# Eight-head attention layer: two of the four score-bank mask products are issued one TensorE step earlier, and the wait that frees the shared projection bank moves with them

A Trainium2 kernel in raw Bass, reviewed for correctness before it was run.

## The reference

~~~python
import numpy as np
import jax
import jax.numpy as jnp
def _softmax(x, axis=-1):
    return jax.nn.softmax(x, axis=axis)
def _gelu(x):
    return jax.nn.gelu(x, approximate=True)
def _silu(x):
    return jax.nn.silu(x)
def _sigmoid(x):
    return jax.nn.sigmoid(x)
def _layernorm(x, axis=-1, eps=1e-05):
    m = jnp.mean(x, axis=axis, keepdims=True)
    v = jnp.var(x, axis=axis, keepdims=True)
    return (x - m) / jnp.sqrt(v + eps)
def _scatter_add(tgt, idx, src, axis=0):
    return tgt.at[idx].add(src)
def _segment_sum(src, seg, n):
    return jax.ops.segment_sum(src, seg, n)
kernel_name = 'mk_adj_preln_d4_adj_r2_1e66c8'
def setup_inputs(seed: int=0):
    np.random.seed(seed)
    _w = jnp.asarray
    def _rec_inputs():
        import jax
        import jax.numpy as jnp
        _gk = jax.random.key(seed)
        x = -7.109e-05 + 0.9999 * jax.random.normal(jax.random.fold_in(_gk, 1), (128, 64, 256), jnp.float32)
        _a = jax.random.bernoulli(jax.random.fold_in(_gk, 2), 0.0625, (128, 64, 64))
        adj = _a
        return (x, adj)
    x, adj = _rec_inputs()
    def _L0_gnn_setup():
        import jax, jax.numpy as jnp
        import numpy as np
        B, S, D, H = (1024, 64, 256, 8)
        HD = D // H
        SCALE = float(1.0 / np.sqrt(HD))
        def _static_masks():
            sq = np.arange(64)
            r = sq // 8
            f = sq % 8
            ri, rj = (r[:, None], r[None, :])
            fi, fj = (f[:, None], f[None, :])
            dr = np.abs(ri - rj)
            df = np.abs(fi - fj)
            eye = np.eye(64, dtype=bool)
            file_m = fi == fj
            rank_m = ri == rj
            diag_m = ri - fi == rj - fj
            adiag_m = ri + fi == rj + fj
            knight_m = (dr == 2) & (df == 1) | (dr == 1) & (df == 2) | eye
            king_m = (dr <= 1) & (df <= 1)
            return np.stack([file_m, rank_m, diag_m, adiag_m, knight_m, king_m])
        STATIC = jnp.asarray(_static_masks())
        EYE = jnp.eye(S, dtype=bool)
        key = jax.random.key(seed)
        ks = jax.random.split(key, 7)
        x = jax.random.normal(ks[0], (B, S, D), jnp.float32)
        ray_mask = jax.random.bernoulli(ks[1], 0.15, (B, S, S))
        attack_mask = jax.random.bernoulli(ks[2], 0.1, (B, S, S))
        s = 1.0 / np.sqrt(D)
        def lin(k):
            k1, k2 = jax.random.split(k)
            W = jax.random.uniform(k1, (D, D), jnp.float32, -s, s)
            b = jax.random.uniform(k2, (D,), jnp.float32, -s, s)
            return (W, b)
        Wq, bq = lin(ks[3])
        Wk, bk = lin(ks[4])
        Wv, bv = lin(ks[5])
        Wo, bo = lin(ks[6])
        return dict(x=x, ray_mask=ray_mask, attack_mask=attack_mask, Wq=Wq, bq=bq, Wk=Wk, bk=bk, Wv=Wv, bv=bv, Wo=Wo, bo=bo)
    _L0_gnn_all = _L0_gnn_setup()
    _L0_gnn_in = {k: v for k, v in _L0_gnn_all.items() if k in ('Wq', 'bq', 'Wk', 'bk', 'Wv', 'bv', 'Wo', 'bo')}
    del _L0_gnn_all
    def _L1_gnn_setup():
        import jax, jax.numpy as jnp
        import numpy as np
        QUERY_DIM = 256
        HEADS = 4
        DIM_HEAD = 64
        INNER = HEADS * DIM_HEAD
        B, N = (4, 1024)
        key = jax.random.key(seed)
        ks = jax.random.split(key, 6)
        s = 1.0 / np.sqrt(QUERY_DIM)
        x = jax.random.normal(ks[0], (B, N, QUERY_DIM), dtype=jnp.float32)
        adjacency_mask = jax.random.randint(ks[1], (B, N, N), 0, 2) > 0
        Wq = jax.random.normal(ks[2], (QUERY_DIM, INNER), dtype=jnp.float32) * s
        Wk = jax.random.normal(ks[3], (QUERY_DIM, INNER), dtype=jnp.float32) * s
        Wv = jax.random.normal(ks[4], (QUERY_DIM, INNER), dtype=jnp.float32) * s
        Wo = jax.random.normal(ks[5], (INNER, QUERY_DIM), dtype=jnp.float32) * (1.0 / np.sqrt(INNER))
        bo = jnp.zeros((QUERY_DIM,), dtype=jnp.float32)
        return {'x': x, 'adjacency_mask': adjacency_mask, 'Wq': Wq, 'Wk': Wk, 'Wv': Wv, 'Wo': Wo, 'bo': bo}
    _L1_gnn_all = _L1_gnn_setup()
    _L1_gnn_in = {k: v for k, v in _L1_gnn_all.items() if k in ('Wq', 'Wk', 'Wv', 'Wo', 'bo')}
    del _L1_gnn_all
    def _L2_gnn_setup():
        import jax, jax.numpy as jnp
        import numpy as np
        B, N, IN, OUT, H = (16, 512, 256, 256, 4)
        key = jax.random.key(seed)
        ks = jax.random.split(key, 10)
        s = 0.03
        return {'h': jax.random.normal(ks[0], (B, N, IN), jnp.float32), 'adj': jax.random.randint(ks[1], (B, N, N), 0, 2) > 0, 'W': jax.random.normal(ks[2], (H, OUT, IN), jnp.float32) * s, 'bW': jax.random.normal(ks[3], (H, OUT), jnp.float32) * s, 'attn': jax.random.normal(ks[4], (H, OUT, OUT), jnp.float32) * s, 'A_w': jax.random.normal(ks[5], (OUT, OUT * H), jnp.float32) * s, 'fc_w': jax.random.normal(ks[6], (OUT, IN), jnp.float32) * s, 'g1_w': jax.random.normal(ks[7], (OUT, OUT), jnp.float32) * s, 'g2_w': jax.random.normal(ks[8], (OUT, OUT), jnp.float32) * s, 'gbias': jax.random.normal(ks[9], (OUT,), jnp.float32) * s}
    _L2_gnn_all = _L2_gnn_setup()
    _L2_gnn_in = {k: v for k, v in _L2_gnn_all.items() if k in ('W', 'bW', 'attn', 'A_w', 'fc_w', 'g1_w', 'g2_w', 'gbias')}
    del _L2_gnn_all
    def _L3_gnn_setup():
        import jax, jax.numpy as jnp
        import numpy as np
        HEAD_NUM = 8
        THRESHOLD = 0.1
        NEG = -10000000000.0
        COS_EPS = 1e-08
        B, S, D = (8, 512, 256)
        D_OUT = 256
        key = jax.random.key(seed)
        ks = jax.random.split(key, 12)
        embs = jax.random.normal(ks[0], (B, S, D), dtype=jnp.float32)
        lengths = jax.random.randint(ks[1], (B,), S // 2, S + 1)
        pad = jnp.arange(S)[None, :] >= lengths[:, None]
        score_mask = pad[:, :, None] | pad[:, None, :]
        sc = 1.0 / np.sqrt(D)
        mk = lambda k, shp: jax.random.normal(k, shp, dtype=jnp.float32) * sc
        return {'embs': embs, 'score_mask': score_mask, 'map_w': mk(ks[2], (D, D)), 'map_b': jnp.zeros((D,), jnp.float32), 'q_w': mk(ks[3], (D, D)), 'q_b': jnp.zeros((D,), jnp.float32), 'k_w': mk(ks[4], (D, D)), 'k_b': jnp.zeros((D,), jnp.float32), 'gcn_map_w': mk(ks[5], (D_OUT, D)), 'gcn_map_b': jnp.zeros((D_OUT,), jnp.float32), 'gcn_W': jax.random.normal(ks[6], (D_OUT // HEAD_NUM, D_OUT // HEAD_NUM), dtype=jnp.float32) * (1.0 / np.sqrt(D_OUT // HEAD_NUM))}
    _L3_gnn_all = _L3_gnn_setup()
    _L3_gnn_in = {k: v for k, v in _L3_gnn_all.items() if k in ('map_w', 'map_b', 'q_w', 'q_b', 'k_w', 'k_b', 'gcn_map_w', 'gcn_map_b', 'gcn_W')}
    del _L3_gnn_all
    return {'x': x, 'adj': adj, 'L0_gnn_Wq': _L0_gnn_in['Wq'], 'L0_gnn_bq': _L0_gnn_in['bq'], 'L0_gnn_Wk': _L0_gnn_in['Wk'], 'L0_gnn_bk': _L0_gnn_in['bk'], 'L0_gnn_Wv': _L0_gnn_in['Wv'], 'L0_gnn_bv': _L0_gnn_in['bv'], 'L0_gnn_Wo': _L0_gnn_in['Wo'], 'L0_gnn_bo': _L0_gnn_in['bo'], 'L1_gnn_Wq': _L1_gnn_in['Wq'], 'L1_gnn_Wk': _L1_gnn_in['Wk'], 'L1_gnn_Wv': _L1_gnn_in['Wv'], 'L1_gnn_Wo': _L1_gnn_in['Wo'], 'L1_gnn_bo': _L1_gnn_in['bo'], 'L2_gnn_W': _L2_gnn_in['W'], 'L2_gnn_bW': _L2_gnn_in['bW'], 'L2_gnn_attn': _L2_gnn_in['attn'], 'L2_gnn_A_w': _L2_gnn_in['A_w'], 'L2_gnn_fc_w': _L2_gnn_in['fc_w'], 'L2_gnn_g1_w': _L2_gnn_in['g1_w'], 'L2_gnn_g2_w': _L2_gnn_in['g2_w'], 'L2_gnn_gbias': _L2_gnn_in['gbias'], 'L3_gnn_map_w': _L3_gnn_in['map_w'], 'L3_gnn_map_b': _L3_gnn_in['map_b'], 'L3_gnn_q_w': _L3_gnn_in['q_w'], 'L3_gnn_q_b': _L3_gnn_in['q_b'], 'L3_gnn_k_w': _L3_gnn_in['k_w'], 'L3_gnn_k_b': _L3_gnn_in['k_b'], 'L3_gnn_gcn_map_w': _L3_gnn_in['gcn_map_w'], 'L3_gnn_gcn_map_b': _L3_gnn_in['gcn_map_b'], 'L3_gnn_gcn_W': _L3_gnn_in['gcn_W']}
def reference(x, adj, L0_gnn_Wq, L0_gnn_bq, L0_gnn_Wk, L0_gnn_bk, L0_gnn_Wv, L0_gnn_bv, L0_gnn_Wo, L0_gnn_bo, L1_gnn_Wq, L1_gnn_Wk, L1_gnn_Wv, L1_gnn_Wo, L1_gnn_bo, L2_gnn_W, L2_gnn_bW, L2_gnn_attn, L2_gnn_A_w, L2_gnn_fc_w, L2_gnn_g1_w, L2_gnn_g2_w, L2_gnn_gbias, L3_gnn_map_w, L3_gnn_map_b, L3_gnn_q_w, L3_gnn_q_b, L3_gnn_k_w, L3_gnn_k_b, L3_gnn_gcn_map_w, L3_gnn_gcn_map_b, L3_gnn_gcn_W):
    import jax
    import jax.numpy as jnp
    def _L0_gnn_ref(x, ray_mask, attack_mask, Wq, bq, Wk, bk, Wv, bv, Wo, bo):
        import jax, jax.numpy as jnp
        import numpy as np
        B, S, D, H = (1024, 64, 256, 8)
        HD = D // H
        SCALE = float(1.0 / np.sqrt(HD))
        def _static_masks():
            sq = np.arange(64)
            r = sq // 8
            f = sq % 8
            ri, rj = (r[:, None], r[None, :])
            fi, fj = (f[:, None], f[None, :])
            dr = np.abs(ri - rj)
            df = np.abs(fi - fj)
            eye = np.eye(64, dtype=bool)
            file_m = fi == fj
            rank_m = ri == rj
            diag_m = ri - fi == rj - fj
            adiag_m = ri + fi == rj + fj
            knight_m = (dr == 2) & (df == 1) | (dr == 1) & (df == 2) | eye
            king_m = (dr <= 1) & (df <= 1)
            return np.stack([file_m, rank_m, diag_m, adiag_m, knight_m, king_m])
        STATIC = jnp.asarray(_static_masks())
        EYE = jnp.eye(S, dtype=bool)
        Bn = x.shape[0]
        def split_heads(t):
            return t.reshape(Bn, S, H, HD).transpose(0, 2, 1, 3)
        q = split_heads(x @ Wq.T + bq)
        k = split_heads(x @ Wk.T + bk)
        v = split_heads(x @ Wv.T + bv)
        scores = jnp.einsum('bhsd,bhtd->bhst', q, k) * SCALE
        mask = jnp.concatenate([jnp.broadcast_to(STATIC[None], (Bn, 6, S, S)), (ray_mask | EYE)[:, None], (attack_mask | EYE)[:, None]], axis=1)
        scores = jnp.where(mask, scores, jnp.float32(-1000000000.0))
        attn = jax.nn.softmax(scores, axis=-1)
        out = jnp.einsum('bhst,bhtd->bhsd', attn, v)
        out = out.transpose(0, 2, 1, 3).reshape(Bn, S, D)
        return out @ Wo.T + bo
    def _L1_gnn_ref(x, adjacency_mask, Wq, Wk, Wv, Wo, bo):
        import jax, jax.numpy as jnp
        import numpy as np
        QUERY_DIM = 256
        HEADS = 4
        DIM_HEAD = 64
        INNER = HEADS * DIM_HEAD
        B, N = (4, 1024)
        scale = DIM_HEAD ** (-0.5)
        def split_heads(t):
            b, n, _ = t.shape
            return t.reshape(b, n, HEADS, DIM_HEAD).transpose(0, 2, 1, 3)
        q = split_heads(x @ Wq)
        k = split_heads(x @ Wk)
        v = split_heads(x @ Wv)
        sim = jnp.einsum('bhid,bhjd->bhij', q, k) * scale
        neg = -jnp.finfo(sim.dtype).max
        sim = jnp.where(adjacency_mask[:, None, :, :], sim, neg)
        attn = jax.nn.softmax(sim, axis=-1)
        out = jnp.einsum('bhij,bhjd->bhid', attn, v)
        out = out.transpose(0, 2, 1, 3).reshape(x.shape[0], x.shape[1], INNER)
        return out @ Wo + bo
    def _L2_gnn_ref(h, adj, W, bW, attn, A_w, fc_w, g1_w, g2_w, gbias):
        import jax, jax.numpy as jnp
        import numpy as np
        B, N, IN, OUT, H = (16, 512, 256, 256, 4)
        Wh = jnp.einsum('bni,hoi->bhno', h, W) + bW[None, :, None, :]
        e = jnp.einsum('bhno,hop->bhnp', Wh, attn)
        scores = jnp.einsum('bhnp,bhmp->bhnm', e, Wh)
        A_mat = jnp.tanh(jnp.where(adj[:, None, :, :], scores, 0.0))
        hp = jax.nn.relu(jnp.einsum('bhnm,bhmo->bhno', A_mat, Wh))
        cat = jnp.transpose(hp, (0, 2, 1, 3)).reshape(hp.shape[0], hp.shape[2], -1)
        ha = cat @ A_w.T
        hf = h @ fc_w.T
        coeff = jax.nn.sigmoid(hf @ g1_w.T + ha @ g2_w.T + gbias)
        return hf * coeff + ha * (1.0 - coeff)
    def _L3_gnn_ref(embs, score_mask, map_w, map_b, q_w, q_b, k_w, k_b, gcn_map_w, gcn_map_b, gcn_W):
        import jax, jax.numpy as jnp
        import numpy as np
        HEAD_NUM = 8
        THRESHOLD = 0.1
        NEG = -10000000000.0
        COS_EPS = 1e-08
        B, S, D = (8, 512, 256)
        D_OUT = 256
        b, s, d = embs.shape
        h, dk = (HEAD_NUM, d // HEAD_NUM)
        sm = score_mask[:, None, :, :]
        keep = (~sm[..., 0:1]).astype(embs.dtype)
        m = embs @ map_w.T + map_b
        sem = m.reshape(b, s, h, dk).transpose(0, 2, 1, 3)
        norm = jnp.maximum(jnp.linalg.norm(sem, axis=-1, keepdims=True), COS_EPS)
        n = sem / norm
        cos = jnp.einsum('bhsd,bhtd->bhst', n, n)
        cos = cos * (~sm).astype(cos.dtype)
        cos_adj = (cos > THRESHOLD).astype(embs.dtype)
        q = (m @ q_w.T + q_b).reshape(b, s, h, dk).transpose(0, 2, 1, 3)
        k = (m @ k_w.T + k_b).reshape(b, s, h, dk).transpose(0, 2, 1, 3)
        scores = jnp.einsum('bhsd,bhtd->bhst', q, k) / jnp.sqrt(jnp.asarray(dk, embs.dtype))
        scores = jnp.where(sm, NEG, scores)
        p_attn = jax.nn.softmax(scores, axis=-1) * keep
        adj = cos_adj * p_attn
        hk = gcn_map_w.shape[0] // h
        sem_h = (embs @ gcn_map_w.T + gcn_map_b).reshape(b, s, h, hk).transpose(2, 0, 1, 3)
        adj_h = adj.transpose(1, 0, 2, 3)
        Ax = jnp.einsum('hbst,hbtd->hbsd', adj_h, sem_h)
        AxW = Ax @ gcn_W.T
        denom = adj_h.sum(-1, keepdims=True) + 1.0
        out = jax.nn.relu(AxW / denom)
        out = out.transpose(1, 2, 0, 3).reshape(b, s, h * hk)
        return out
    h = jnp.maximum(_layernorm(x, axis=-1), 0.0)
    x = x + _L0_gnn_ref(h, adj, adj, L0_gnn_Wq, L0_gnn_bq, L0_gnn_Wk, L0_gnn_bk, L0_gnn_Wv, L0_gnn_bv, L0_gnn_Wo, L0_gnn_bo)
    h = jnp.maximum(_layernorm(x, axis=-1), 0.0)
    x = x + _L1_gnn_ref(h, adj, L1_gnn_Wq, L1_gnn_Wk, L1_gnn_Wv, L1_gnn_Wo, L1_gnn_bo)
    h = jnp.maximum(_layernorm(x, axis=-1), 0.0)
    x = x + _L2_gnn_ref(h, adj, L2_gnn_W, L2_gnn_bW, L2_gnn_attn, L2_gnn_A_w, L2_gnn_fc_w, L2_gnn_g1_w, L2_gnn_g2_w, L2_gnn_gbias)
    h = jnp.maximum(_layernorm(x, axis=-1), 0.0)
    x = x + _L3_gnn_ref(h, adj, L3_gnn_map_w, L3_gnn_map_b, L3_gnn_q_w, L3_gnn_q_b, L3_gnn_k_w, L3_gnn_k_b, L3_gnn_gcn_map_w, L3_gnn_gcn_map_b, L3_gnn_gcn_W)
    return x
_drawn_inputs = setup_inputs
def setup_inputs(seed=0):
    import zlib
    import numpy as np
    out = dict(_drawn_inputs(seed))
    spreads = {'L1_gnn_bo': (0.0, 0.1),
     'L3_gnn_map_b': (0.0, 0.8),
     'L3_gnn_q_b': (0.0, 0.8),
     'L3_gnn_k_b': (0.0, 0.8),
     'L3_gnn_gcn_map_b': (0.0, 0.292)}
    factors = {'L0_gnn_Wq': 5.791,
     'L0_gnn_bq': 8.0,
     'L0_gnn_Wk': 5.698,
     'L0_gnn_bk': 8.0,
     'L0_gnn_bv': 2.733,
     'L2_gnn_g1_w': 3.398,
     'L2_gnn_g2_w': 3.06,
     'L2_gnn_gbias': 8.0,
     'L3_gnn_map_w': 5.15,
     'L3_gnn_q_w': 6.148,
     'L3_gnn_k_w': 6.115}
    for name, (base, spread) in spreads.items():
        noise = np.random.default_rng([zlib.crc32(name.encode()), seed]).standard_normal(out[name].shape)
        drawn = base * np.exp(spread * noise) if base else spread * noise
        out[name] = jnp.asarray(drawn.astype(out[name].dtype))
    for name, factor in factors.items():
        out[name] = (out[name] * factor).astype(out[name].dtype)
    return out
~~~

## The kernel before

This version passed the check below.

Parts that the change does not touch are left out, as marked.

~~~python
from contextlib import ExitStack
import math
import numpy as np
import concourse.bass as bass
from concourse import mybir
ALU = mybir.AluOpType
ACT = mybir.ActivationFunctionType
AX = mybir.AxisListType
F32 = mybir.dt.float32
F32R = mybir.dt.float32r
BF16 = mybir.dt.bfloat16
U8 = mybir.dt.uint8
P = 128
S = 64
D = 256
KC = D // P
PAIRS = 2
TOK = PAIRS * P
NB = TOK // S
BANK = 512
WARM = 10
MASKED = float(2.0 ** 100)
LN_EPS = 1e-5
LINE = 256
BASE = 160
ROWS = BASE % LINE
HELD_BY_ROWS = (BASE + 64) % LINE
MOVED_BY_ROWS = (BASE + 192) % LINE
HELD, MOVED = 0, 192
GROUPS = 32
AHEAD = 2
def tile(ctx, nc, name, shape, dtype=F32, at=HELD):
    n = math.prod(shape[1:])
    if n < P:
        return ctx.enter_context(nc.sbuf_tensor(name, shape, dtype))
    pad = at // mybir.dt.size(dtype)
    flat = ctx.enter_context(nc.sbuf_tensor(name, [shape[0], pad + n], dtype, align_bytes=LINE))[:, pad:pad + n]
# ... lines 38 to 91 left out
class Core:
    def __init__(self, nc, ctx, groups):
# ... lines 94 to 97 left out
        self.ps = ctx.enter_context(nc.psum_tensor("banks", [P, 8, BANK], F32))
        self.x_res = tile(ctx, nc, "x_res", [P, 2, PAIRS, D], F32)
        self.y = tile(ctx, nc, "y", [P, 2, PAIRS, D], F32)
    def named_signal(self, name, per_group=1):
        if name not in self.signals:
            self.signals[name] = Signal(self.ctx.enter_context(self.nc.semaphore(name)), per_group)
        assert self.signals[name].per_group == per_group, name
        return self.signals[name]
    def named_dma_signal(self, name):
        if name not in self.dma_signals:
            self.dma_signals[name] = [Signal(self.ctx.enter_context(self.nc.semaphore(f"{name}_{i}")), 8)
                                      for i in range(2)]
        return self.dma_signals[name]
    def once(self, name):
        if name not in self.counters:
            self.counters[name] = Once(self.ctx.enter_context(self.nc.semaphore(name)))
# ... lines 114 to 249 left out
class EarlyLoads:
    FIRST, LAST = 2, 5
# ... lines 252 to 261 left out
def attention_layer(core, ln, tag, x_dram, y_dram, adj, matrices, biases, heads, static_mask, weights, loaded_early,
                    early, products=None):
    nc, ps, groups = core.nc, core.ps, core.groups
    HD = D // heads
    HPC = P // HD
    NT = HPC // 2
    ROWS_OF_TILE = PAIRS * KC * 2
    BLOCKS = PAIRS * 2
    direct = heads == 8
    VW = HD if direct else HD + 1
    SCALE = float(HD) ** -0.5
    bq, bk, bv, bo = biases
    ctx = ExitStack()
    with ctx:
# ... lines 276 to 283 left out
        k = sb("k", [P, 2, KC, TOK], F32, MOVED)
        v = sb("v", [P, 2, PAIRS, 2, HPC, VW], F32, HELD if direct else MOVED)
        shifted = sb("shifted", [P, 2, NT, ROWS_OF_TILE, S])
        prob = sb("prob", [P, 2, NT, ROWS_OF_TILE, S])
        smax = sb("smax", [P, 2, NT, ROWS_OF_TILE])
        probT = sb("probT", [P, 2, NT, BLOCKS, P], F32, MOVED if direct else HELD)
        rz = sb("rz", [P, 2, NT, ROWS_OF_TILE])
        if direct:
            z = sb("z", [P, 2, NT, ROWS_OF_TILE])
            weighted = sb("weighted", [P, 2, NT, ROWS_OF_TILE, S])
            oT = sb("oT", [P, 2, KC, TOK])
        else:
# ... lines 296 to 303 left out
        allowed_ready = s("allowed_ready")
        mask_ready = s("mask_ready")
        q_in_psum, k_in_psum, v_in_psum = s("q_in_psum"), s("k_in_psum"), s("v_in_psum")
        q_ready = s("q_ready")
        k_ready = s("k_bd_act_ready")
        v_act_ready, v_dve_ready = s("v_act_ready"), s("v_dve_ready")
        sfx = f"_of_{NT}"
        scores_in_psum = s("scores_in_psum" + sfx, NT)
        smax_ready = s("smax_ready" + sfx, NT)
        shifted_ready = s("shifted_ready" + sfx, NT)
        prob_ready = s("prob_ready" + sfx, NT)
        probT_in_psum = s("probT_in_psum" + sfx, NT)
        probT_ready = s("probT_ready" + sfx, NT)
        o_in_psum, rz_ready, o_ready = s("o_in_psum"), s("rz_ready" + sfx, NT), s("o_ready")
        if direct:
            z_ready, weighted_ready = s("z_ready", NT), s("weighted_ready", NT)
        oT_in_psum, oT_hi_ready, oT_lo_ready = s("oT_in_psum"), s("oT_hi_ready"), s("oT_lo_ready")
        proj_in_psum, x_bo_ready, y_ready = s("proj_in_psum"), s("x_bo_ready"), s("y_ready")
        used = ln.used + ["x_res_loaded", "adj_loaded", "y_stored", "mask_ready", "q_in_psum",
                          "k_in_psum", "v_in_psum", "q_ready", "k_bd_act_ready",
                          "v_act_ready", "v_dve_ready", "oT_in_psum", "oT_hi_ready", "oT_lo_ready", "proj_in_psum", "y_ready"]
        if static_mask is not None:
            used += ["allowed_ready"]
        if bo is not None:
            used += ["x_bo_ready"]
        used += ["z_ready", "weighted_ready"] if direct else ["o_in_psum", "o_ready"]
        used += [n + sfx for n in ("scores_in_psum", "smax_ready", "shifted_ready", "prob_ready",
                                   "probT_in_psum", "probT_ready", "rz_ready")]
        B_HT = 0
        B_OT = 6 if direct else 0
        B_Q, B_K, B_V, B_PROJ = 1, 0 if direct else 2, 1, 3
        B_S, B_O = 2 if direct else 4, 6
        B_PT = [4, 5] if direct else [5]
        W = ROWS_OF_TILE // 2 * S
# ... lines 338 to 341 left out
        def of_tile(t):
            return ps[:, B_S + 2 * t:B_S + 2 * t + 2, 0:W].rearrange("q a (j t) -> q a j t", t=S)
        def heads_of_v(b, c):
            return ps[b * S:(b + 1) * S, B_V, :].rearrange("q (p n) -> q p n", p=PAIRS)[
# ... lines 346 to 353 left out
        def products_in(g, k):
            return products is not None and g.reg is None and g.c == groups + k
        block = ctx.enter_context(nc.Block())
        @block.sync
        def _(sp):
# ... lines 359 to 368 left out
            def step(g):
                gn = ln.group(g.back(-1))
                if g.reg is None and g.c == EarlyLoads.FIRST - 1:
                    after_dma(sp, y_stored, Group(None, -2))
                    after_dma(sp, y_stored, Group(None, -1))
                if gn is not None:
                    ln.load(sp, gn)
                if g.reg is None and g.c == EarlyLoads.FIRST:
                    sp.wait_ge(lo_split.sem, 4)
                early.issue(sp, g)
                if g.exists(groups):
                    after(sp, mask_ready, g.back(2), apart=core)
                    sp.dma_start(adj_u8[:, g.slot], adj[bass.ds(g.times(TOK), TOK), :]
                                 .rearrange("(p q) t -> q p t", q=P)).then_inc(adj_loaded[g.slot].sem, 16)
# ... lines 383 to 387 left out
                if e.exists(groups):
                    after(sp, y_ready, e, apart=core)
                    sp.dma_start(tokens_of(y_dram, e), y[:, e.slot]).then_inc(y_stored[e.slot].sem, 16)
            run_steps(sp, step, groups, 3, ahead=2)
# ... lines 392 to 394 left out
        def _(pool):
# ... lines 396 to 401 left out
            def step(g):
                gn = ln.group(g)
                c2, e = g.back(2), g.back(3)
                if direct and e.exists(groups):
                    after(pool, oT_hi_ready, e)
                    known(pool, proj_in_psum, e.back(2))
                    nc.gpsimd.tensor_tensor(oT_lo[:, e.slot], oT[:, e.slot], oT_hi[:, e.slot],
                                            ALU.subtract).then_inc(oT_lo_ready.sem, 1)
                if gn is not None:
                    ln.root(pool, gn)
                if direct and c2.exists(groups):
                    for t in range(NT):
                        after(pool, rz_ready, c2, t + 1)
                        known(pool, probT_in_psum, c2.back(2), t + 1)
# ... lines 416 to 418 left out
                if g.exists(groups):
                    after_dma(pool, adj_loaded, g, apart=core)
                    (known if direct else after)(pool, scores_in_psum, g.back(2), apart=core)
                    if static_mask is None:
                        nc.gpsimd.tensor_scalar(mask[:, g.slot], adj_u8[:, g.slot], -1.0, MASKED,
                                                ALU.add, ALU.mult).then_inc(mask_ready.sem, 1)
                    else:
                        nc.gpsimd.tensor_scalar(allowed[:, g.slot], adj_u8[:, g.slot], -1.0, MASKED,
                                                ALU.add, ALU.mult).then_inc(allowed_ready.sem, 1)
                        after(pool, allowed_ready, g)
                        nc.gpsimd.tensor_tensor(mask[:, g.slot], allowed[:, g.slot],
                                                core.not_eye64[:].unsqueeze(1).to_broadcast([P, PAIRS, S]),
                                                ALU.mult).then_inc(mask_ready.sem, 1)
                r = g.back(2)
                if r.exists(groups):
                    after_dma(pool, x_res_loaded, r)
                    known(pool, y_ready, r.back(2))
                    nc.gpsimd.tensor_tensor(x_bo[:, r.slot], x_res[:, r.slot],
                                            bo_row[:].unsqueeze(1).to_broadcast([P, PAIRS, D]),
# ... lines 438 to 440 left out
        def _(act):
# ... lines 442 to 462 left out
            def step(g):
# ... lines 464 to 482 left out
                def exponential(t):
                    after(act, shifted_ready, c2, t + 1)
                    known(act, weighted_ready if direct else probT_in_psum, c2.back(2), t + 1)
                    nc.scalar.activation(prob[:, c2.slot, t], shifted[:, c2.slot, t], ACT.Exp,
# ... lines 487 to 493 left out
                def evacuate_T(dst, bank, n):
# ... lines 495 to 499 left out
                    return last
                if not direct and c2.exists(groups):
                    exponential(0)
                if products_in(g, 1):
                    products.evacuate(act, (1,))
                if b1.exists(groups):
                    after(act, q_in_psum, b1)
                    known(act, scores_in_psum, b1.back(2))
                    evacuate_T(q, B_Q, 0).then_inc(q_ready.sem, 1)
                if direct and c2.exists(groups):
                    exponential(0)
                if b1.exists(groups):
                    after(act, k_in_psum, b1)
                    evacuate_T(k, B_K, 1).then_inc(k_ready.sem, 1)
                if direct and c2.exists(groups):
                    exponential(1)
                if gn is not None:
                    ln.apply(act, gn)
                if c2.exists(groups):
                    for t in range(NT):
                        after(act, probT_in_psum, c2, t + 1)
                        known(act, oT_in_psum if direct else o_in_psum, c2.back(2))
# ... lines 522 to 536 left out
        def _(dve):
# ... lines 538 to 560 left out
            def step(g):
                gn = ln.group(g)
                c2, b1, e = g.back(2), g.back(1), g.back(3)
                def softmax_shift(t):
# ... lines 565 to 569 left out
                    nc.vector.tensor_tensor(shifted[:, c2.slot, t].rearrange("q (a j) t -> q a j t", a=2), of_tile(t),
                                            top.unsqueeze(3).to_broadcast([P, 2, ROWS_OF_TILE // 2, S]),
                                            ALU.subtract).then_inc(shifted_ready.sem, 1)
                def split_oT():
                    after(dve, oT_hi_ready, e)
# ... lines 575 to 613 left out
                if e.exists(groups):
# ... lines 615 to 617 left out
                    nc.vector.tensor_tensor(y[:, e.slot], ps[:, B_PROJ, :].rearrange("q (p d) -> q p d", p=PAIRS),
                                            x_bo[:, e.slot], ALU.add).then_inc(y_ready.sem, 1)
                if b1.exists(groups):
                    after(dve, v_in_psum, b1)
# ... lines 622 to 624 left out
                    last.then_inc(v_dve_ready.sem, 1)
                if not direct and gn is not None:
                    known(dve, v_in_psum, gn.back(2))
                    ln.evacuate_lo(dve, gn, B_HT)
                if not direct and c2.exists(groups):
                    bank = ps[:, B_O:B_O + KC, 0:PAIRS * HPC * VW].rearrange("q c (p h e) -> q p c h e", p=PAIRS, e=VW)
                    after(dve, o_in_psum, c2)
                    nc.vector.reciprocal(rz[:, c2.slot, 0].rearrange("q (p c h) -> q p c h", p=PAIRS, c=KC),
                                         bank[:, :, :, :, HD]).then_inc(rz_ready.sem, 1)
                    after(dve, rz_ready, c2)
                    known(dve, oT_in_psum, c2.back(2))
                    r_of = rz[:, c2.slot, 0].rearrange("q (p c h) -> q p c h", p=PAIRS, c=KC)
                    for c in range(KC):
                        last = nc.vector.tensor_tensor(
                            o[:, c2.slot, :, c * P:(c + 1) * P].rearrange("q p (h e) -> q p h e", e=HD),
                            bank[:, :, c, :, 0:HD], r_of[:, :, c].unsqueeze(3).to_broadcast([P, PAIRS, HPC, HD]), ALU.mult)
                    last.then_inc(o_ready.sem, 1)
            run_steps(dve, step, groups, 3)
        @block.tensor
        def _(pe):
            pe.wait_ge(core.constants_ready.sem, 1)
            if first:
                for _ in range(WARM):
                    nc.tensor.matmul(ps[:, B_O, 0:P], core.ident, core.ident, start=True, stop=True)
                ln.transpose(pe, g0, B_HT)
            ident_bf = core.ident_bf
            halves_of_rows = (slice(0, S), slice(S, P))
            weights_waited = [0]
            def weight(n):
                return (w_hi[n], w_lo[n])
            def split_of(n):
                if n >= weights_waited[0]:
                    pe.wait_ge(lo_split.sem, n + 1)
                    weights_waited[0] = n + 1
            def project_T(n, src_hi, src_lo, bank):
                split_of(n)
                for oc in range(KC):
                    for c in range(KC):
                        last = mm3(nc, ps[:, bank, oc * TOK:(oc + 1) * TOK], weight(n), (src_hi, src_lo),
                                   c == 0, c == KC - 1,
                                   lambda w: w[:, c, oc * P:(oc + 1) * P], lambda a: a[:, c, :])
                return last
            def project(n, src_hi, src_lo, bank):
                split_of(n)
                for p in range(PAIRS):
                    for c in range(KC):
                        last = mm3(nc, ps[:, bank, p * D:(p + 1) * D], (src_hi, src_lo), weight(n),
                                   c == 0, c == KC - 1,
                                   lambda a: a[:, c, p * P:(p + 1) * P], lambda w: w[:, c, :])
                return last
            def step(g):
                gn = ln.group(g)
                c2, b1, e = g.back(2), g.back(1), g.back(3)
                def mask_bank(hp):
                    u, bank = c2.slot, B_S + hp
                    rows_of_mask = mask[:, u].unsqueeze(2).to_broadcast([P, PAIRS, KC, S])
                    for r in halves_of_rows:
                        out = ps[r, bank, 0:W]
                        if static_mask is None:
                            nc.tensor.matmul(out, ident_bf[:, r], rows_of_mask, start=True, stop=False, skip_group_check=True)
                            continue
                        fixed = static_mask[:].rearrange("q (h t) -> q h t", t=S)
                        both = hp + HPC < fixed.shape[1]
                        if both:
                            nc.tensor.matmul(out, ident_bf[:, r],
                                             fixed[:, hp::HPC].unsqueeze(1).to_broadcast([P, PAIRS, KC, S]),
                                             start=True, stop=False, skip_group_check=True)
                        else:
                            of_chunk = out.rearrange("q (p c t) -> q p c t", p=PAIRS, c=KC)
                            nc.tensor.matmul(of_chunk[:, :, 0], ident_bf[:, r],
                                             fixed[:, hp].unsqueeze(1).to_broadcast([P, PAIRS, S]),
                                             start=True, stop=False, skip_group_check=True)
                            nc.tensor.matmul(of_chunk[:, :, 1], ident_bf[:, r], mask[:, u],
                                             start=False, stop=False, skip_group_check=True)
                if c2.exists(groups):
                    u = c2.slot
                    (known if direct else after)(pe, mask_ready, c2)
                    known(pe, q_ready, c2)
                    (known if direct else after)(pe, k_ready, c2)
                    known(pe, probT_ready, c2.back(1))
                    if direct:
                        after(pe, y_ready, c2.back(2))
                    for hp in range(HPC):
                        mask_bank(hp)
                    for p in range(PAIRS):
                        for c in range(KC):
                            col = (p * KC + c) * S
                            for b in range(2):
                                toks = slice((2 * p + b) * S, (2 * p + b + 1) * S)
                                for hp in range(HPC):
                                    r = slice(hp * HD, (hp + 1) * HD)
                                    last = nc.tensor.matmul(ps[b * S:(b + 1) * S, B_S + hp, col:col + S],
                                                            q[r, u, c, toks], k[r, u, c, toks],
                                                            start=False, stop=True, skip_group_check=True)
                                    if (p, c, b) == (PAIRS - 1, KC - 1, 1) and hp % 2 == 1:
                                        last.then_inc(scores_in_psum.sem, 1)
                def transpose_o():
                    after(pe, o_ready, e)
                    known(pe, ln.hT_lo_ready, e.back(-2))
                    for c in range(KC):
                        for p in range(PAIRS):
                            last = nc.tensor.transpose(ps[:, B_OT, c * TOK + p * P:c * TOK + (p + 1) * P],
                                                       o[:, e.slot, p, c * P:(c + 1) * P], core.ident)
                    last.then_inc(oT_in_psum.sem, 1)
                def queries():
                    known(pe, ln.hT_hi_ready, b1)
                    after(pe, v_act_ready, b1.back(1))
                    after(pe, ln.hT_lo_ready, b1)
                    known(pe, v_dve_ready, b1.back(1))
                    project_T(0, ln.hT_hi[:, b1.slot], ln.hT_lo[:, b1.slot], B_Q).then_inc(q_in_psum.sem, 1)
                def keys():
                    known(pe, k_ready, b1.back(1))
                    project_T(1, ln.hT_hi[:, b1.slot], ln.hT_lo[:, b1.slot], B_K).then_inc(k_in_psum.sem, 1)
                def transpose_prob(src, ready, t):
                    after(pe, ready, c2, t + 1)
                    if NT == 1:
                        known(pe, probT_ready, c2.back(1), 1)
                    pr = src[:, c2.slot, t].rearrange("p h t -> p (h t)")
                    for j in range(BLOCKS):
                        last = nc.tensor.transpose(ps[:, B_PT[t], j * P:(j + 1) * P], pr[:, j * P:(j + 1) * P], core.ident)
                    last.then_inc(probT_in_psum.sem, 1)
                def project_out():
                    known(pe, oT_hi_ready, e)
                    known(pe, y_ready, e.back(1))
                    after(pe, oT_lo_ready, e)
                    if direct:
                        after(pe, shifted_ready, c2, 1)
                    project(3, oT_hi[:, e.slot], oT_lo[:, e.slot], B_PROJ).then_inc(proj_in_psum.sem, 1)
                def values():
                    after(pe, q_ready, b1)
                    project(2, ln.hT_hi[:, b1.slot], ln.hT_lo[:, b1.slot], B_V).then_inc(v_in_psum.sem, 1)
                if b1.exists(groups):
                    queries()
                if products_in(g, 1):
                    after(pe, k_ready, g.back(2))
                    products.multiply(pe, (0,), early)
                if not direct and e.exists(groups):
                    transpose_o()
                if products_in(g, 1):
                    after(pe, v_act_ready, g.back(2))
                    after(pe, v_dve_ready, g.back(2))
                    products.multiply(pe, (1,), early)
                if products_in(g, 2):
                    products.multiply(pe, (6, 7), early)
                if b1.exists(groups):
                    keys()
                if not direct and c2.exists(groups):
                    transpose_prob(prob, prob_ready, 0)
                if e.exists(groups):
                    project_out()
                if products_in(g, 1):
                    products.multiply(pe, (2, 3), early)
                if b1.exists(groups):
                    values()
                if direct and c2.exists(groups):
                    transpose_prob(weighted, weighted_ready, 0)
                if gn is not None:
                    if direct:
                        known(pe, ln.hT_lo_ready, gn.back(1))
                        after(pe, k_ready, b1)
                    else:
                        known(pe, oT_lo_ready, gn.back(3))
                    ln.transpose(pe, gn, B_HT)
                if direct and c2.exists(groups):
                    transpose_prob(weighted, weighted_ready, 1)
                if c2.exists(groups):
                    u = c2.slot
                    known(pe, v_act_ready, c2, apart=core)
                    known(pe, v_dve_ready, c2, apart=core)
                    if not direct:
                        after(pe, probT_ready, c2, apart=core)
                        known(pe, o_ready, c2.back(1), apart=core)
                        for p in range(PAIRS):
                            for hp in range(HPC):
                                col = (p * HPC + hp) * VW
                                for b in range(2):
                                    for c in range(KC):
                                        r = slice(c * S, (c + 1) * S)
                                        last = nc.tensor.matmul(
                                            ps[b * S:(b + 1) * S, B_O + c, col:col + VW],
                                            probT[r, u, 0, hp * PAIRS + p, b * S:(b + 1) * S],
                                            v[r, u, p, b, hp], start=True, stop=True, skip_group_check=True)
                        last.then_inc(o_in_psum.sem, 1)
                    else:
                        known(pe, oT_hi_ready, c2.back(1), apart=core)
                        for t in range(NT):
                            after(pe, probT_ready, c2, t + 1, apart=core)
                            for p in range(PAIRS):
                                for b in range(2):
                                    col = (2 * p + b) * S
                                    for hp in (2 * t, 2 * t + 1):
                                        for c in range(KC):
                                            r = slice(c * S, (c + 1) * S)
                                            last = nc.tensor.matmul(
                                                ps[hp * HD:(hp + 1) * HD, B_OT + c, col:col + S], v[r, u, p, b, hp],
                                                probT[r, u, t, (hp - 2 * t) * PAIRS + p, b * S:(b + 1) * S],
                                                start=True, stop=True, skip_group_check=True)
                        last.then_inc(oT_in_psum.sem, 1)
                if products_in(g, 1):
                    products.multiply(pe, (4, 5), early)
            run_steps(pe, step, groups, 3)
    core.end_layer(used)
def static_masks():
    sq = np.arange(S)
    r, f = sq // 8, sq % 8
    dr, df = np.abs(r[:, None] - r[None, :]), np.abs(f[:, None] - f[None, :])
    masks = np.stack([df == 0, dr == 0, r[:, None] - f[:, None] == r[None, :] - f[None, :],
                      r[:, None] + f[:, None] == r[None, :] + f[None, :],
                      (dr == 2) & (df == 1) | (dr == 1) & (df == 2) | np.eye(S, dtype=bool),
                      (dr <= 1) & (df <= 1)])
    bias = np.where(masks, 0.0, -MASKED).astype(np.float32)
    return np.tile(bias.transpose(1, 0, 2).reshape(S, -1), (2, 1))
def constants():
    eye = np.eye(S, dtype=np.float32)
    eye64 = np.tile(eye, (2, 1))
# ... lines 840 to 866 left out
class GatedGraphWeights:
    W_MAP, W_QT, W_KT, W_MAPT, W_GMAP = range(5)
# ... lines 869 to 883 left out
    def load(self, sp):
        HD = D // 8
# ... lines 886 to 894 left out
    B_SMALL = 4
    B_WIDE = ((0, 5), (1, 6), (3, 7))
# ... lines 897 to 939 left out
def gated_graph_layer(core, ln, x_dram, y_dram, adj, weights):
    nc, ps, groups = core.nc, core.ps, core.groups
    heads, HD = 8, D // 8
    HPC = P // HD
    VW = HD + 1
    NT = PAIRS
    SCALE = float(HD) ** -0.5
    THRESHOLD = 0.1
    ctx = ExitStack()
    with ctx:
# ... lines 950 to 957 left out
        nT = sb("nT", [P, 2, KC, TOK])
        v = sb("v", [P, 2, PAIRS, 2, HPC, VW], F32, MOVED)
        m = sb("m", [P, 2, PAIRS * heads, HD])
        m_sq = sb("m_sq", [P, 2, PAIRS * heads, HD])
# ... lines 962 to 965 left out
        part16, part8, part4, part2 = [sb(f"part{w}", [P, 2, PAIRS * heads, w]) for w in (16, 8, 4, 2)]
        shifted = sb("shifted", [P, 2, NT, heads, S])
        prob = sb("prob", [P, 2, NT, heads, S])
        linked = sb("linked", [P, 2, NT, heads, S])
        smax = sb("smax", [P, 2, NT, heads])
        PH = PAIRS * HPC
        z, den, r_den, factor = [sb(n, [P, 2, KC, PH]) for n in ("z", "den", "r_den", "factor")]
        linkedT = sb("linkedT", [P, 2, NT, 2 * PAIRS, P])
        t = sb("t", [P, 2, PAIRS, D])
        x_res, y = core.x_res, core.y
        s, d = core.named_signal, core.named_dma_signal
        x_res_loaded, adj_loaded, y_stored = d("x_res_loaded"), d("adj_loaded"), d("y_stored")
        mask_ready, keep_ready = s("mask_ready"), s("keep_ready")
        q_in_psum, k_in_psum, sem_in_psum, m_in_psum = s("q_in_psum"), s("k_in_psum"), s("v_in_psum"), s("m_in_psum")
        q_ready, m_ready, m_sq_ready = s("q_ready"), s("m_ready"), s("m_sq_ready")
# ... lines 981 to 986 left out
        smax_ready = s("smax_ready_of_2", 2)
        shifted_ready = s("shifted_ready_of_2", 2)
        prob_ready = s("prob_ready_of_2", 2)
        z_ready = s("z_ready", 2)
# ... lines 991 to 994 left out
        factor_steps = s("factor_steps", 3)
        o_in_psum, t_ready, y_ready = s("o_in_psum"), s("o_ready"), s("y_ready")
        used = ln.used + ["x_res_loaded", "adj_loaded", "y_stored", "mask_ready", "keep_ready", "q_in_psum", "k_in_psum",
                          "v_in_psum", "m_in_psum", "q_ready", "m_ready", "m_sq_ready", "norm_parts", "norm_sq_ready", "norm_cl_ready",
                          "r_norm_ready", "n_ready", "nT_in_psum", "nT_ready", "k_bd_act_ready",
                          "v_dve_ready", "scores_in_psum_of_2", "smax_ready_of_2", "shifted_ready_of_2",
                          "prob_ready_of_2", "z_ready", "cos_in_psum", "linked_ready", "probT_in_psum_of_2",
                          "probT_ready_of_2", "o_in_psum", "factor_steps", "o_ready", "y_ready"]
        B_HT = B_NT = B_K = 0
        B_M = B_SEM = 1
        B_S, B_Q, B_O = 2, 2, 6
        W = HPC * S
        preset = core.once("setup_preset_l3")
        def of_tile(i, cols):
            banks = slice(B_S + 2 * i, B_S + 2 * i + 2)
            return ps[:, banks, cols].rearrange("q a (j t) -> q a j t", t=S)
        def by_bank(a):
# ... lines 1012 to 1014 left out
        def _(sp):
            def step(g):
                gn = ln.group(g.back(-1))
                if g.reg is None and g.c == EarlyLoads.FIRST - 1:
                    after_dma(sp, y_stored, Group(None, -2))
                    after_dma(sp, y_stored, Group(None, -1))
                if gn is not None:
                    ln.load(sp, gn)
                if g.exists(groups):
                    after(sp, mask_ready, g.back(2), apart=core)
                    sp.dma_start(adj_u8[:, g.slot], adj[bass.ds(g.times(TOK), TOK), :]
                                 .rearrange("(p q) t -> q p t", q=P)).then_inc(adj_loaded[g.slot].sem, 16)
                r = g.back(2)
                if r.exists(groups):
                    after(sp, y_ready, r.back(2), apart=core)
                    sp.dma_start(x_res[:, r.slot], tokens_of(x_dram, r)).then_inc(x_res_loaded[r.slot].sem, 16)
                e = g.back(3)
                if e.exists(groups):
                    after(sp, y_ready, e, apart=core)
                    sp.dma_start(tokens_of(y_dram, e), y[:, e.slot]).then_inc(y_stored[e.slot].sem, 16)
            run_steps(sp, step, groups, 3, ahead=2)
# ... lines 1036 to 1038 left out
        def _(pool):
            nc.gpsimd.memset(v[:, :, :, :, :, HD:VW], 1.0).then_inc(preset.sem, 1)
            pool.wait_ge(core.constants_ready.sem, 1)
            def step(g):
# ... lines 1043 to 1067 left out
                if c2.exists(groups):
                    after(pool, mask_ready, c2, apart=core)
                    known(pool, factor_steps, c2.back(2), apart=core)
                    nc.gpsimd.tensor_scalar(keep[:, c2.slot], mask[:, c2.slot, :, 0], 1.0 / MASKED, 1.0, ALU.mult,
                                            ALU.add).then_inc(keep_ready.sem, 1)
                if g.exists(groups):
# ... lines 1074 to 1076 left out
                    nc.gpsimd.tensor_scalar(mask[:, g.slot], adj_u8[:, g.slot], -MASKED, None,
                                            ALU.mult).then_inc(mask_ready.sem, 1)
                if b1.exists(groups):
                    u = b1.slot
# ... lines 1081 to 1088 left out
                if e.exists(groups):
                    after_dma(pool, x_res_loaded, e)
                    after_dma(pool, y_stored, e.back(2))
                    after(pool, t_ready, e)
                    nc.gpsimd.tensor_tensor(y[:, e.slot], t[:, e.slot], x_res[:, e.slot], ALU.add).then_inc(y_ready.sem, 1)
            run_steps(pool, step, groups, 3)
        @block.scalar
        def _(act):
            act.wait_ge(core.constants_ready.sem, 1)
            act.wait_ge(weights.made.sem, weights.MADE)
            def step(g):
                gn = ln.group(g)
                c2, b1 = g.back(2), g.back(1)
                def exponentials(i):
                    after(act, shifted_ready, c2, i + 1)
                    known(act, linked_ready, c2.back(2), i + 1)
                    known(act, z_ready, c2.back(2), i + 1)
# ... lines 1106 to 1141 left out
        def _(dve):
            dve.wait_ge(core.constants_ready.sem, 1)
            dve.wait_ge(weights.made.sem, weights.MADE)
            def step(g):
                gn = ln.group(g)
                c2, b1, e = g.back(2), g.back(1), g.back(3)
                def softmax_shift(i):
# ... lines 1149 to 1154 left out
                    nc.vector.tensor_tensor(by_bank(shifted[:, u, i]), of_tile(i, slice(0, W)),
                                            smax[:, u, i].rearrange("q (a j) -> q a j", a=2).unsqueeze(3).to_broadcast(
                                                [P, 2, HPC, S]), ALU.subtract).then_inc(shifted_ready.sem, 1)
                def link(i):
                    u = c2.slot
# ... lines 1160 to 1165 left out
                def gate_output():
                    u = e.slot
                    o = ps[:, B_O:B_O + KC, 0:PH * VW].rearrange("q c (h e) -> q c h e", e=VW)
                    keep_of_heads = keep[:, u].unsqueeze(1).unsqueeze(3).to_broadcast([P, KC, PAIRS, HPC])
                    of_pairs = lambda a: a[:, u].rearrange("q c (p h) -> q c p h", p=PAIRS)
                    after(dve, keep_ready, e)
# ... lines 1172 to 1179 left out
                    for c in range(KC):
                        last = nc.vector.scalar_tensor_tensor(
                            out=t[:, u, :, c * P:(c + 1) * P].rearrange("q p (h e) -> q p h e", e=HD),
                            in0=o[:, c, :, 0:HD].rearrange("q (p h) e -> q p h e", p=PAIRS), scalar=0.0,
                            in1=factor[:, u, c].rearrange("q (p h) -> q p h", p=PAIRS).unsqueeze(3).to_broadcast([P, PAIRS, HPC, HD]),
                            op0=ALU.max, op1=ALU.mult)
                    last.then_inc(t_ready.sem, 1)
# ... lines 1187 to 1342 left out
class GraphAttentionWeights:
    def __init__(self, core, ctx, w):
        nc = core.nc
        H, CH, WC = 4, 4 * KC, 4 * D + 4
        PITCH = 4 * D + S
# ... lines 1348 to 1400 left out
def graph_attention_layer(core, ln, x_dram, y_dram, adjT, weights, loaded_early, next_weights):
    nc, ps, groups = core.nc, core.ps, core.groups
    H = 4
    CH = H * KC
    WC = H * D + H
    UNITS = ((0, 0, 512), (1, 0, 512), (0, 512, 256), (0, 768, WC - 768), (1, 512, 256), (1, 768, WC - 768))
    graph_attention_setup(core, weights, loaded_early, next_weights)
    ctx = ExitStack()
    with ctx:
# ... lines 1410 to 1448 left out
        B_HT = B_YT = 0
        B_G, B_WH, B_HF = (1, 2, 3, 1), (2, 3, 1, 2, 3, 1), 2
        B_GATE, B_S = 3, 4
        B_HP, B_HA = ((5, 6), (4, 7)), (7, 5)
        HEADS_OF_POOL, HEADS_OF_DVE = slice(0, 2), slice(2, H)
# ... lines 1454 to 1555 left out
        def _(dve):
            def step(g):
# ... lines 1558 to 1609 left out
                if e.exists(groups):
# ... lines 1611 to 1613 left out
                    nc.vector.tensor_tensor(y[:, e.slot], ps[:, B_YT, :].rearrange("q (p d) -> q p d", p=PAIRS),
                                            x_res[:, e.slot], ALU.add).then_inc(y_ready.sem, 1)
                if b1.exists(groups):
                    evacuate_g(2)
# ... lines 1618 to 1771 left out
def graph_attention_setup(core, weights, loaded_early, next_weights):
    nc, ps, w = core.nc, core.ps, weights.w
    H = 4
    CH = H * KC
    HD = H * D
# ... lines 1777 to 1781 left out
    with ExitStack() as ctx:
# ... lines 1783 to 1790 left out
        B_V = 7
# ... lines 1792 to 1869 left out
def build(nc, a, out):
    hidden = [nc.dram_tensor(f"hidden_{i}", (GROUPS * TOK, D), F32, kind="Internal").ap() for i in range(3)]
# ... lines 1872 to 1897 left out
def layout(t):
    n = {k: np.ascontiguousarray(v) for k, v in t.items()}
    T = lambda w: np.ascontiguousarray(w.T)
# ... lines 1901 to 1921 left out
def kernel(**inputs):
# ... lines 1923 to 1926 left out
    a = {k: nc.dram_tensor(k, v.shape, mybir.dt.from_np(v.dtype), kind="ExternalInput").ap()
         for k, v in arrays.items()}
    out = nc.dram_tensor("out", (GROUPS * TOK, D), F32, kind="ExternalOutput").ap()
# ... lines 1930 to 1933 left out
~~~

## The change

In the eight-head layer, TensorE starts each score bank with a mask product and then accumulates q·k onto it. The change issues the mask products of the first two score banks for the next group at the end of the current step, ahead of the value products that wait for `probT_ready`. TensorE thus has work during that wait and a shorter start to the next step. The wait that frees the bank shared with the output projection moves to the new place, and the four-head layer keeps its order.

~~~diff
--- before.py
+++ after.py
@@ -674,10 +674,11 @@
                 return last
             def step(g):
                 gn = ln.group(g)
                 c2, b1, e = g.back(2), g.back(1), g.back(3)
-                def mask_bank(hp):
-                    u, bank = c2.slot, B_S + hp
+                EARLY_MASKS = 2 if NT == 2 else 0
+                def mask_bank(of, hp):
+                    u, bank = of.slot, B_S + hp
                     rows_of_mask = mask[:, u].unsqueeze(2).to_broadcast([P, PAIRS, KC, S])
                     for r in halves_of_rows:
                         out = ps[r, bank, 0:W]
                         if static_mask is None:
@@ -701,12 +702,10 @@
                     (known if direct else after)(pe, mask_ready, c2)
                     known(pe, q_ready, c2)
                     (known if direct else after)(pe, k_ready, c2)
                     known(pe, probT_ready, c2.back(1))
-                    if direct:
-                        after(pe, y_ready, c2.back(2))
-                    for hp in range(HPC):
-                        mask_bank(hp)
+                    for hp in range(EARLY_MASKS, HPC):
+                        mask_bank(c2, hp)
                     for p in range(PAIRS):
                         for c in range(KC):
                             col = (p * KC + c) * S
                             for b in range(2):
@@ -786,8 +785,14 @@
                         known(pe, oT_lo_ready, gn.back(3))
                     ln.transpose(pe, gn, B_HT)
                 if direct and c2.exists(groups):
                     transpose_prob(weighted, weighted_ready, 1)
+                if EARLY_MASKS and b1.exists(groups):
+                    known(pe, shifted_ready, c2, 1)
+                    known(pe, mask_ready, b1)
+                    after(pe, y_ready, e)
+                    for hp in range(EARLY_MASKS):
+                        mask_bank(b1, hp)
                 if c2.exists(groups):
                     u = c2.slot
                     known(pe, v_act_ready, c2, apart=core)
                     known(pe, v_dve_ready, c2, apart=core)
~~~

## The check

The check is the build for the chip, then a run in the instruction-level simulator with its race detector on. The run must end, and the outputs must be finite and agree with the reference within bounds. The ways it can end:

A. it passes
B. a data race: two accesses to the same memory (SBUF, PSUM or DRAM) that nothing orders, a PSUM bank conflict among them
C. a semaphore race: a wait that different increments can meet, or an increment or clear that is not ordered with a wait and can change what the wait sees
D. deadlock or hang: instructions wait on each other for ever, whether the build finds the cycle, the simulator stops, or the run times out
E. NaN or inf turns up in an output or on the way
F. wrong values: finite, but they differ from the reference by more than the check allows
G. a read of memory that was never written or still holds another tile's data, or an access out of bounds
H. the build refuses the kernel: no space, an operand or instruction that the hardware rules do not allow, or a check of the builder such as low-precision accumulation
I. the chip stops the program with an error

## The review, before the run

With `heads == 8`: HD=32, HPC=4, NT=2, W=256. Score banks are 2..5, `B_PT` is 4 and 5, `B_PROJ` is 3, `B_OT` is 6 and 7, and banks 0 and 1 serve hT/K and Q/V. The early products write banks 2 and 3 for `b1` = g-1 at the end of step g.

**Bank 2.** Its last reader is the DVE shift of tile 0 of `c2` = g-2. From g=3, `project_out` contains `after(pe, shifted_ready, c2, 1)`. At g=2 `e` does not exist and that wait is absent. However, `transpose_prob(weighted, weighted_ready, 0)` has already waited, and the chain shifted, prob, rz, weighted covers the read. At g=1 there is no earlier score group. Safe.

**Bank 3.** It holds scores of g-2, then the projection of `e` = g-3, which DVE reads to make `y`. The new `after(pe, y_ready, e)` stands before the products. The removed wait at the start of step g+1 named `c2.back(2)` = g-3, the same group. It ran when 0 <= g-1 < groups, and the new one runs under the same condition. So `known(pe, y_ready, e.back(1))` in the next `project_out` has the same support, and the last step is unchanged.

**Between mask and scores.** After the early `start=True` products, TensorE writes only banks 6 and 7, then masks in banks 4 and 5, then scores with `start=False`. Nothing reopens banks 2 or 3, so the written-bits stay as the masks left them. Banks 4 and 5 still follow the `probT_ready` waits of the previous step.

**Mask data.** `both = hp + HPC < fixed.shape[1]` with six static heads gives 4<6 and 5<6, so hp=0 and hp=1 take only the static mask (heads 0,4 and 1,5). The per-group `mask` is read only by hp=2 and hp=3, which stay in the old place with `c2.slot`. `known(pe, mask_ready, b1)` is therefore not load-bearing. It also holds: Pool issues mask g-1 before the weighted products of step g.

**First trip.** At g=1 no c2 work follows the early block. Step 2 formerly reached its first mask product through `known` lines and a negative `y_ready` group. TensorE has waited on the same things as before when it first reads `static_mask`.

**Counts.** Groups 0..31 get early masks at g=1..32 and scores at g=2..33, one for one. No increment was added or removed. The four-head layer has `EARLY_MASKS` = 0, so `range(0, HPC)` covers both banks. The dropped wait was guarded by `direct`, which coincides with NT=2.

**Deadlock.** This deserves the least trust, because part of the DVE and ACT steps is not shown. TensorE now waits for `y_ready` g-3 before issuing the value products of g-2. A cycle needs `y` of g-3 to depend on `oT_in_psum` of g-2.
- `y` needs `proj_in_psum` of g-3, issued earlier in this step, and `x_bo` of g-3, made in Pool step g-1.
- DVE work ahead of `y` needs scores, exponentials and hT transposes, whose TensorE sources all precede the new block.
- The visible consumers of `oT_hi_ready` (Pool, `split_oT`, `project_out`, and the value products through `c2.back(1)`) use g-3, so the evacuation of g-2 appears to belong to the next step.
- The DVE value evacuation comes after `y`, and its source `values()` is already issued.

A hidden evacuation of `c2`'s oT ahead of `y` would hang. Nothing visible suggests one.

**Reused SBUF.** q, k, v, probT and mask slots are read in the same steps as before, and ahead of the same increments. SP and Pool waits are untouched.

**Numerics and build.** The operands, shapes and per-bank accumulation order are the same. `mask_bank` has no caller left with the old signature in the code shown.

A 87%, B 4%, C 1%, D 5%, E 0.5%, F 1%, G 0.5%, H 0.7%, I 0.3%.

Forecast: A

## The result

The version passed the check. It also gave the right result on a Trainium2 chip.

## An earlier try

An earlier version of this change failed with a data race:

~~~text
PsumBankConflict: PSUM bank conflict (core 0): PE WRITE(banks) and the earlier DVE READ(banks) both use PSUM bank 3, partitions 0-31, and nothing orders them: the earlier instruction is DVE instruction #55 and engine PE is only synchronized with DVE instructions through #54. Two engines may not access one 2048-byte PSUM bank within the same 32-partition quadrant at the same time, reads included and whether or not their bytes overlap (here partitions 0-127 on DVE and 0-63 on PE): the bank is one single-ported RAM per partition and the hardware does not arbitrate. On trn2 the NEFF runs to completion and NRT reports TRAINIUM_NC_ERROR_TYPE_PSUM_COLLISION (NRT_EXEC_COMPLETED_WITH_ERR, code 1004), a colliding read can return corrupted data and a colliding Activation or DVE write is mostly dropped; measured for every pairing of a PE write, an Activation read or write and a DVE read or write in one block, clean across quadrants and across banks. Order the two with a semaphore wait, or put them on different banks. (neuron-cc's scheduler fences such pairs, in a pass concourse does not run; Tile serializes the accesses to each PSUM bank.)
[cut]
~~~

From that version to this one:

~~~diff
--- before.py
+++ after.py
@@ -697,20 +697,18 @@
                                              start=True, stop=False, skip_group_check=True)
                             nc.tensor.matmul(of_chunk[:, :, 1], ident_bf[:, r], mask[:, u],
                                              start=False, stop=False, skip_group_check=True)
                 if c2.exists(groups):
                     u = c2.slot
                     (known if direct else after)(pe, mask_ready, c2)
                     known(pe, q_ready, c2)
                     (known if direct else after)(pe, k_ready, c2)
                     known(pe, probT_ready, c2.back(1))
-                    if direct:
-                        after(pe, y_ready, c2.back(2))
                     for hp in range(EARLY_MASKS, HPC):
                         mask_bank(c2, hp)
                     for p in range(PAIRS):
                         for c in range(KC):
                             col = (p * KC + c) * S
                             for b in range(2):
                                 toks = slice((2 * p + b) * S, (2 * p + b + 1) * S)
                                 for hp in range(HPC):
                                     r = slice(hp * HD, (hp + 1) * HD)
@@ -785,18 +783,19 @@
                         after(pe, k_ready, b1)
                     else:
                         known(pe, oT_lo_ready, gn.back(3))
                     ln.transpose(pe, gn, B_HT)
                 if direct and c2.exists(groups):
                     transpose_prob(weighted, weighted_ready, 1)
                 if EARLY_MASKS and b1.exists(groups):
                     known(pe, shifted_ready, c2, 1)
                     known(pe, mask_ready, b1)
+                    after(pe, y_ready, e)
                     for hp in range(EARLY_MASKS):
                         mask_bank(b1, hp)
                 if c2.exists(groups):
                     u = c2.slot
                     known(pe, v_act_ready, c2, apart=core)
                     known(pe, v_dve_ready, c2, apart=core)
                     if not direct:
                         after(pe, probT_ready, c2, apart=core)
                         known(pe, o_ready, c2.back(1), apart=core)
~~~

## Why

The change moves two PSUM writers, the mask products of banks 2 and 3, one step earlier on TensorE. It holds because every earlier user of those banks is still ordered before them.

**Bank 3.** For `direct`, `B_S` is 2 and `B_PROJ` is 3, so bank 3 serves in turn as score bank `hp` = 1 and as the output projection.
- In step g, `project_out()` fills it for `e` = g-3. DVE then reads `ps[:, B_PROJ, :]` to make `y` and signals `y_ready`.
- The early block follows in the same TensorE step, and its `start=True` products overwrite the bank.
- `after(pe, y_ready, e)` stands directly before them.
- The removed wait ran at the top of step g+1 and named `c2.back(2)` = (g-1)-2 = g-3, the same group. The wait moved together with the write it guards.

**The earlier try decides this.** It issued the early products but left the `y_ready` wait at the top of the next step. The race detector reported a PE write and a DVE read on "PSUM bank 3, partitions 0-31, and nothing orders them". TensorE was ordered after DVE "only" through #54, while the read was #55. Moving the wait is the sole difference between the two versions, and the later one passed. The tool's extents fit: the PE write covers partitions 0-63, the first of `halves_of_rows`, and the DVE read covers 0-127, as the `y` addition does. Beyond the conflict, an overwritten projection would also have given a wrong `y`.

**Bank 2.** Its DVE readers in the code shown work on score tile 0, which spans banks 2 and 3, so the waits named here also cover the score reads of bank 3. `project_out()` already has `after(pe, shifted_ready, c2, 1)`. In step 2 no `e` exists, and `transpose_prob(weighted, weighted_ready, 0)` comes first; weighted values are made from the shifted scores. So `known(pe, shifted_ready, c2, 1)` adds no wait that was missing.

**Why only two banks.** `B_PT` is `[4, 5]`. At the early point banks 4 and 5 hold transposed probabilities, and `after(pe, probT_ready, c2, t + 1, apart=core)` comes later in TensorE's order. With `EARLY_MASKS` = 4 the products would overwrite them before that wait (not run).

**Accumulation.** After the early masks TensorE writes banks 6 and 7, then the masks of banks 4 and 5, then the scores with `start=False`. Banks 2 and 3 are not reopened, so the scores still add to the masks. Early masks run in steps 1 to 32, and their scores in steps 2 to 33. `products_in(g, 1)` can hold only in step 33, whose scores come first.

**Operands.** With six static masks and HPC = 4, `both` is true for `hp` 0 and 1. Of the mask data these banks take only `static_mask`, and the per-group `mask` is read only by the two late banks.

**Progress.** The new wait stands ahead of the value products of g-2. It asks for `y` of g-3, whose projection TensorE issued earlier in the same step. Naming `c2` instead of `e` would hang: the projection of g-2 is issued by TensorE in step g+1, behind the wait (not run).

**Not settled.** The tool does not say that DVE #55 is the `y` addition; that is inferred from the bank, the partitions and the fix. How `known` is checked, and parts of the DVE and ACT steps, are in lines left out, and there the passing run stands in for the reading. No timing is shown, so the gain is unproven.

## On a chip

The chip run gave the right result, but nothing shown gives its timing, so whether the earlier masks fill the wait is open. The tool message on the earlier try says the hardware does not arbitrate a shared bank, and the Trainium skill's PSUM page ("PSUM — Partial Sum Buffer") says the same, so the safety of the projection in bank 3 rests on the `y_ready` wait in the code and not on the chip.

## The review in hindsight

The review was right. The deciding step is its bank 3 paragraph: "The new `after(pe, y_ready, e)` stands before the products. The removed wait at the start of step g+1 named `c2.back(2)` = g-3, the same group." That is the exact point on which the earlier try failed and this version passed. It also compared the conditions under which the old and new waits run, which closed the first and last steps.

It placed its least trust in a possible cycle through `y_ready`. It named a dependency that would close such a cycle, the `oT` evacuation of g-2 ahead of `y`, and the run showed no hang.

"At g=1 there is no earlier score group. Safe." considers only scores, not setup work or an earlier layer that used bank 2 or 3. The "First trip" paragraph supplies what is needed for that, although it speaks only of `static_mask`: in the code shown no TensorE work follows the early block at g=1, and TensorE has waited on the same things as before, so the first early mask keeps the order it had in the version that passed.

## What to carry to other kernels

When a PSUM write is moved earlier on its engine, list every role its bank plays and move each wait that guards the bank along with it. A wait left at the old place now stands behind the write; here that gave a bank conflict although the wait itself was correct. Rewrite the wait's group index from the new step and check that it names the same group. Then check that its producer does not need anything the waiting engine issues later.
